# A change to a kernel

A Trainium2 kernel in raw Bass. Each change is traced through the code before it is run; then its result is given, and at the end why.

## The inputs

The reference program's inputs, by name, type and shape:

~~~text
L0_attn_x: float32 [2, 1024, 256]
L0_attn_W_attn: float32 [256, 768]
L0_attn_W_proj: float32 [256, 256]
L0_attn_lambda_q1: float32 [256]
L0_attn_lambda_k1: float32 [256]
L0_attn_lambda_q2: float32 [256]
L0_attn_lambda_k2: float32 [256]
L0_ffn_W_syn: float32 [1024, 256]
L0_ffn_b_syn: float32 [1024]
L0_ffn_W_out: float32 [256, 1024]
L0_ffn_b_out: float32 [256]
L0_ffn_gamma: float32 [256]
L0_ffn_beta: float32 [256]
L1_attn_Wq: float32 [256, 2048]
L1_attn_Wk: float32 [256, 2048]
L1_attn_Wv: float32 [256, 2048]
L1_attn_Wo: float32 [2048, 256]
L1_attn_bo: float32 [256]
L1_ffn_w1: float32 [256, 256]
L1_ffn_w3: float32 [256, 256]
L1_ffn_w2: float32 [256, 256]
L1_ffn_wr: float32 [8, 256]
~~~

## The kernel

This version passes the check below. Parts that the changes do not touch are left out, as marked.

~~~python
import math
from contextlib import ExitStack
import concourse.bass as bass
from concourse import mybir
F32 = mybir.dt.float32
F32R = mybir.dt.float32r
U32 = mybir.dt.uint32
ALU = mybir.AluOpType
ACT = mybir.ActivationFunctionType
AX = mybir.AxisListType
P = 128
EPS = 1e-5
LAMBDA_INIT = 0.8 - 0.6 * math.exp(-0.3 * 0)
def as_f32(ap):
    return ap.bitcast(F32)
class Dims:
    def __init__(self, x, w_syn, wq):
        self.B, self.S, self.E = x.shape
        self.TOK = self.B * self.S
        self.NT = self.TOK // P
        self.CH = 512
        self.TPC = self.CH // P
        self.NC = self.TOK // self.CH
        self.KT = self.E // P
        self.H = 16
        self.HD = self.E // self.H
        self.G = 4
        self.NG = self.H // self.G * self.B
        self.N = w_syn.shape[0]
        self.INNER = wq.shape[1]
        self.NCH = self.INNER // P
class Store:
# ... lines 33 to 35 left out
    def sb(self, name, shape, dt=F32):
        return self.ctx.enter_context(self.nc.sbuf_tensor(f"{self.stage}_{name}", shape, dt))
    def ps(self, name, shape):
        return self.ctx.enter_context(self.nc.psum_tensor(f"{self.stage}_{name}", shape, F32))
    def sem(self, name):
        s = self.ctx.enter_context(self.nc.semaphore(f"{self.stage}_{name}"))
        self.sems.append(s.num)
        return s
# ... lines 44 to 52 left out
    def link(ins):
        done[0] += 1
        ins.then_inc(sem, 1)
        eng.wait_ge(sem, done[0])
    return link
class NormWork:
    def __init__(self, st, tiles, tag=""):
# ... lines 60 to 64 left out
        self.t0 = st.sb("t0" + tag, [P, tiles])
# ... lines 66 to 70 left out
        ins = nc.vector.bn_stats(w.stats[:, j, :], x)
    link(ins)
    for j in range(len(tiles)):
        ins = nc.vector.bn_aggr(w.mv[:, j, :], w.stats[:, j, :])
# ... lines 75 to 98 left out
        ins = nc.tensor.matmul(out, a, b, start=first and n == 0, stop=last and n == len(terms) - 1)
    return ins
def stage_qkv(nc, d, io, keep, scratch):
    with ExitStack() as ctx:
        st = Store(nc, ctx, "qkv")
        X, ident, kst = keep["X"], keep["ident"], keep["kst"]
        q_dram, vall = scratch["qk"], keep["v"]
        w_raw = st.sb("w_raw", [P, d.KT, 3 * d.E])
        w_hi = st.sb("w_hi", [P, d.KT, 3 * d.E], F32R)
        w_lo = st.sb("w_lo", [P, d.KT, 3 * d.E], F32R)
        NQ = 2 * d.E // P
        qk_lo = keep["qk_lo"]
# ... lines 111 to 117 left out
        row = st.sb("row", [1, P])
# ... lines 119 to 131 left out
        v_ps, v_ok, v_init, pad_ok = (st.sem(n) for n in ("v_ps", "v_ok", "v_init", "pad_ok"))
        id_ok, stack_in = st.sem("id_ok"), st.sem("stack_in")
        HD2 = d.HD // 2
        scale = float(HD2) ** -0.5
        x_tiles = io["L0_attn_x"].rearrange("b (t p) e -> p (b t) e", p=P)
        def halves(k, part):
            src = w_raw[:, k, 0:2 * d.E].rearrange("p (a z h e) -> p z h a e", a=2, z=2, e=HD2)[:, part]
            return [src] + [x[:, k, part * d.E:(part + 1) * d.E].rearrange("p (h a e) -> p h a e", a=2, e=HD2)
                            for x in (w_hi, w_lo)]
        with nc.Block() as block:
            @block.sync
            def _(sp):
                for c in range(d.NC):
                    sl = slice(c * d.TPC, (c + 1) * d.TPC)
                    sp.dma_start(X[:, sl, :], x_tiles[:, sl, :]).then_inc(x_in[c], 16)
# ... lines 147 to 153 left out
                for c in range(d.NC):
                    b, t0 = c * d.CH // d.S, c * d.CH % d.S
                    for j in range(NQ):
                        sp.wait_ge(qk_lo_ok, NQ * c + j + 1)
                        sp.wait_ge(qk_hi_ok, NQ * c + j + 1)
                        for part, src in ((0, qk_hi), (1, qk_lo)):
                            sp.dma_start(q_dram[part, b, P * j:P * (j + 1), t0:t0 + d.CH],
                                         as_f32(src[:, c % 2, j, :])).then_inc(qk_out[c % 2], 16)
                    if c == d.S // d.CH - 1:
                        sp.wait_ge(pad_ok, 2 * len(kst))
                        for i in range(d.S // d.CH):
                            sp.wait_ge(qk_out[i], 32 * NQ)
                        load_stack(d, keep, scratch, 0, sp, stack_in)
                sp.wait_ge(stack_in, 16 * STACK_LOADS)
            @block.gpsimd
            def _(pool):
                link = chain(pool, gp)
                link(nc.gpsimd.memset(ident[:], 0.0))
                nc.gpsimd.affine_select(out=ident[:], in_=ident[:], compare_op=ALU.not_equal, fill=1.0, base=0,
# ... lines 173 to 179 stand in the diff
                    nc.gpsimd.memset(as_f32(kst[i // 2][rows, :, :]), 1.0).then_inc(pad_ok, 1)
                    pool.wait_ge(pad_ok, i + 1)
            @block.vector
            def _(dve):
                link = chain(dve, dv)
                def normal(c):
                    dve.wait_ge(x_in[c], 16)
                    norm_stats(nc, dve, link, w[c % 2], [X[:, d.TPC * c + j, :] for j in range(d.TPC)], c // 2 + 1)
# ... lines 188 to 192 left out
                def low(c):
                    for k in range(d.KT):
                        dve.wait_ge(hi_ok, d.KT * c + k + 1)
                        nc.vector.tensor_tensor(xt_lo[:, c % 2, k, :], ps_t[:, k, :],
                                                as_f32(xt_hi[:, c % 2, k, :]), ALU.subtract).then_inc(lo_ok, 1)
                def low_qk(c):
                    for j in range(NQ):
# ... lines 200 to 207 left out
                        else:
                            nc.vector.tensor_tensor(qk_lo[:, c % 2, j, :], ps_q[:, j, :],
                                                    as_f32(qk_hi[:, c % 2, j, :]), ALU.subtract).then_inc(qk_lo_ok, 1)
# ... lines 211 to 215 left out
                nc.vector.reduce_sum(lam[0:1, 0:2], lam_pr[:], AX.X).then_inc(dots, 1)
                for k in range(d.KT):
                    dve.wait_ge(w_hi_ok, k + 1)
                    for part in range(2):
                        src, hi, lo = halves(k, part)
                        for a in range(2):
                            nc.vector.tensor_tensor(lo[:, :, a], src[:, :, a], as_f32(hi)[:, :, a], ALU.subtract)
                    nc.vector.tensor_tensor(w_lo[:, k, 2 * d.E:], w_raw[:, k, 2 * d.E:], as_f32(w_hi[:, k, 2 * d.E:]),
                                            ALU.subtract).then_inc(w_lo_ok, 1)
# ... lines 225 to 230 left out
                nc.vector.tensor_scalar(r[:, 0], r[:, 0], scale, None, ALU.mult).then_inc(row_ok, 1)
# ... lines 232 to 241 left out
            def _(act):
                def high(c):
                    for k in range(d.KT):
# ... lines 245 to 247 left out
                        nc.scalar.activation(xt_hi[:, c % 2, k, :], ps_t[:, k, :], ACT.Copy).then_inc(hi_ok, 1)
                norm_root(nc, act, w[0], 1)
                act.wait_ge(w_in, 16)
                for k in range(d.KT):
# ... lines 252 to 254 left out
                    nc.scalar.activation(w_hi[:, k, 2 * d.E:], w_raw[:, k, 2 * d.E:], ACT.Copy).then_inc(w_hi_ok, 1)
# ... lines 256 to 258 left out
                for c in range(d.NC):
# ... lines 260 to 263 left out
                    for j in range(NQ):
# ... lines 265 to 267 left out
                        nc.scalar.activation(qk_hi[:, c % 2, j, :], ps_q[:, j, :], ACT.Copy,
                                             scale=qs[:, 0:1] if j < NQ // 2 else 1.0).then_inc(qk_hi_ok, 1)
                    if c + 1 < d.NC:
                        high(c + 1)
                    for j in range(2):
                        act.wait_ge(v_ps, 2 * c + j + 1)
                        if c == 0:
                            act.wait_ge(v_init, 1)
                        t = d.TPC * c + 2 * j
                        nc.scalar.activation(vall[:, t:t + 2, :, 0:d.HD],
                                             ps_v[:, j, :, :].rearrange("p t (h e) -> p t h e", e=d.HD),
                                             ACT.Copy).then_inc(v_ok, 1)
            @block.tensor
            def _(pe):
# ... lines 282 to 296 left out
                for c in range(d.NC):
                    pe.wait_ge(lo_ok, d.KT * (c + 1))
                    for j in range(NQ):
                        if c >= 1:
                            pe.wait_ge(qk_lo_ok, NQ * (c - 1) + j + 1)
                        for k in range(d.KT):
                            cols = slice(j * P, (j + 1) * P)
# ... lines 304 to 321 left out
ROW2 = 64
def load_stack(d, keep, scratch, g, sp, sem):
    b, h0 = g // (d.NG // d.B), g % (d.NG // d.B) * d.G
    qst, kst = keep["qst"][g % len(keep["qst"])], keep["kst"][g % len(keep["kst"])]
    for base, dst, parts in ((0, qst, (0, 1, 0)), (d.E, kst, (0, 0, 1))):
        for n, part in enumerate(parts):
            src = scratch["qk"][part, b, base + h0 * d.HD:base + (h0 + d.G) * d.HD, :]\
                .rearrange("(j r e) t -> r e j t", r=2, e=d.HD)
            for r in range(2):
                row = ROW2 * r + n * d.HD
                sp.dma_start(as_f32(dst[row:row + d.HD, :, :]), src[r]).then_inc(sem, 16)
def stage_attention(nc, d, io, keep, scratch):
    with ExitStack() as ctx:
        st = Store(nc, ctx, "att")
        AO, ident, qst, kst, tern, sc, vall = (keep[n] for n in ("AO", "ident", "qst", "kst", "tern", "sc", "v"))
        NS = d.S // P
        NB = d.S // d.CH
        HD, G = d.HD, d.G
        PAIRS = G // 2
        RING = len(qst)
        PR = 6
# ... lines 343 to 355 stand in the diff
        ps_s = st.ps("ps_s", [P, BANKS, d.CH])
        ps_m = st.ps("ps_m", [P, 2, 2, d.CH])
        ps_o = st.ps("ps_o", [P, d.CH])
        load = [st.sem(f"load{i}") for i in range(RING)]
        nm_in = [st.sem(f"nm_in{i}") for i in range(2)]
        gp = st.sem("gp")
# ... lines 362 to 387 stand in the diff
            for c in range(2):
                slot = 2 * (u + LAG) + (0 if u % NS == 0 else c)
# ... lines 390 to 397 stand in the diff
                def load_group(g):
                    if g >= RING:
                        sp.wait_ge(sc_ps, PAIRS * SPG * (g - RING + 1))
# ... lines 401 to 468 stand in the diff
                        rows = slice(ROW2 * r, ROW2 * r + 3 * HD + 2)
                        ins = nc.tensor.matmul(ps_s[:, (n + r) % BANKS, :], kst[g % RING][rows, j, s * P:(s + 1) * P],
                                               qst[g % RING][rows, j, t * d.CH:(t + 1) * d.CH], start=True, stop=True)
                    ins.then_inc(sc_ps, 1)
                def value_half(u, c):
                    g, t, s = u // SPG, u // NS, u % NS
                    b, h0 = g // (d.NG // d.B), g % (d.NG // d.B) * G
                    pe.wait_ge(exp_ok, G * (u + 1))
                    if s == 0 and c == 0 and t:
                        pe.wait_ge(o_rd, t)
                    if s == 0 and c:
                        return
                    cols = slice(c * HALF, (c + 1) * HALF) if s else slice(0, d.CH)
                    for h in range(G):
                        ins = nc.tensor.matmul(ps_o[32 * h:32 * h + 32, cols], vall[:, NS * b + s, h0 + h, :],
                                               prob[:, u % PR, h, cols], start=s == 0,
                                               stop=s == NS - 1 and c == 1)
                    ins.then_inc(pv_ok, 1 if s else 2)
# ... lines 487 to 517 stand in the diff
                        if u < STEPS:
                            score_pair(u, j)
                        for x in todo[:1]:
                            side_unit(*x)
# ... lines 522 to 524 left out
                    for x in todo:
                        side_unit(*x)
            @block.scalar
# ... lines 528 to 549 stand in the diff
                        if j == 0 and u >= PR:
                            act.wait_ge(pv_ok, 2 * (u - PR + 1))
                        act.wait_ge(sc_ps, PAIRS * u + j + 1)
                        for r in range(2):
                            nc.scalar.activation(prob[:, u % PR, 2 * j + r, :], ps_s[:, (n + r) % BANKS, :],
                                                 ACT.Exp).then_inc(exp_ok, 1)
                    last = u - LAG
                    if last > 0 and last % NS == NS - 1:
# ... lines 558 to 590 stand in the diff
                                                ALU.mult).then_inc(m_rd, 1)
def stage_mlp(nc, d, io, keep):
# ... lines 593 to 599 stand in the diff
        TPC = d.TPC
        ROUNDS = 4
        AIM = KEEP - 4.0
# ... lines 603 to 605 left out
        Z = st.sb("z", [P, d.NT, d.N])
        ws_t = st.sb("ws_t", [P, d.KT * d.N], F32R)
        wo_t = st.sb("wo_t", [P, d.KT * d.N])
# ... lines 609 to 612 left out
        ones = st.sb("ones", [P, P])
# ... lines 614 to 640 left out
        ps_t = st.ps("ps_t", [P, d.KT, d.CH])
        ps_p = st.ps("ps_p", [P, 2, d.CH])
        ps_z = st.ps("ps_z", [P, 2, d.N])
# ... lines 644 to 650 stand in the diff
        zvar, zroot, lev_ok, cnt_ok = (st.sem(n) for n in ("zvar", "zroot", "lev_ok", "cnt_ok"))
        flag_ok, any_ps, hid_ok, o_ps, o_rd = (st.sem(n) for n in ("flag_ok", "any_ps", "hid_ok", "o_ps", "o_rd"))
        xb_ok, y_ok, x_ok = st.sem("xb_ok"), st.sem("y_ok"), st.sem("x_ok")
        ring = []
        for s in range(d.NC + DEPTH - 1):
            for j0 in (0, 2):
                ring += [(kind, TPC * c + j) for kind, c in (("h", s - 3), ("z", s)) for j in (j0, j0 + 1)
# ... lines 658 to 665 left out
        with nc.Block() as block:
            @block.sync
            def _(sp):
                sp.dma_start(wp[:], io["L0_attn_W_proj"].rearrange("(k p) n -> p k n", p=P)).then_inc(w_in[0], 16)
                sp.dma_start(below[:, 0, :], io["L0_ffn_b_syn"].rearrange("(a n) -> a n", a=1)
                             .to_broadcast([P, d.N])).then_inc(w_in[1], 16)
                for i, name in enumerate(("b_out", "gamma", "beta")):
                    src = io["L0_ffn_" + name].rearrange("(a n) -> a n", a=1)
                    sp.dma_start(vecs[:, i, :], src.to_broadcast([P, d.E])).then_inc(w_in[2], 16)
# ... lines 675 to 682 stand in the diff
                pool.wait_ge(w_in[2], 48)
                for s in range(d.NC + DEPTH - 1):
                    enter, _, _, leave = steps(s)
# ... lines 686 to 704 left out
            def _(dve):
# ... lines 706 to 719 left out
                def low(c):
                    for k in range(d.KT):
                        dve.wait_ge(hi_ok, d.KT * c + k + 1)
                        nc.vector.scalar_tensor_tensor(out=xt_lo[:, k, :], in0=ps_t[:, k, :], scalar=sc[:, 0:1],
                                                       in1=as_f32(xt_hi[:, k, :]), op0=ALU.mult,
                                                       op1=ALU.subtract).then_inc(lo_ok, 1)
# ... lines 726 to 735 left out
                def first_level(c):
# ... lines 737 to 740 left out
                    nc.vector.tensor_scalar(nlev[:, cs], lev[:, cs], -1.0, None, ALU.mult).then_inc(lev_ok, 1)
# ... lines 742 to 747 left out
                def next_level(c, r):
# ... lines 749 to 775 left out
                    nc.vector.tensor_scalar(nlev[:, cs], LEV, -1.0, None, ALU.mult).then_inc(lev_ok, 1)
# ... lines 777 to 826 left out
                def closed(c):
# ... lines 828 to 833 left out
                    if c == d.NC - 1:
# ... lines 835 to 839 left out
                        nc.vector.tensor_tensor(X[:, sl, :], X[:, sl, :], y[:], ALU.add).then_inc(x_ok, 1)
                residual(0)
                for s in range(d.NC + DEPTH):
# ... lines 843 to 855 left out
                    if s == 0:
                        dve.wait_ge(bs_h, 1)
                        nc.vector.tensor_tensor(bs_lo[:], below[:, 0, :], as_f32(bs_hi[:]), ALU.subtract)\
                            .then_inc(bs_ok, 1)
# ... lines 860 to 901 left out
            def _(act):
                def evacuate(items):
                    for kind, i in items:
                        n = ring.index((kind, i))
                        act.wait_ge(ring_ps, n + 1)
                        src = ps_z[:, n % 2, :]
                        if kind == "z":
                            dst = Z[:, i, :]
                        else:
                            dst = ht[:, i % TPC, :]
                            if i >= TPC:
                                act.wait_ge(o_ps, i - TPC + 1)
                        nc.scalar.activation(dst, src, ACT.Copy).then_inc(ring_rd, 1)
                def counts(c, r):
                    act.wait_ge(lev_ok, ROUNDS * c + r + 1)
                    for j in range(TPC):
# ... lines 918 to 921 left out
                        nc.scalar.activation(junk[:, n % 2, :], Z[:, t, :], ACT.Sign, bias=nlev[:, t:t + 1],
                                             accum_out=sgn[:, t:t + 1]).then_inc(cnt_ok, 1)
                def attended(c):
                    for k in range(d.KT):
# ... lines 926 to 928 left out
                        nc.scalar.activation(at[:, k, :], ps_t[:, k, :], ACT.Copy).then_inc(at_ok, 1)
                def high(c):
                    for k in range(d.KT):
                        act.wait_ge(t_ps, d.KT * c + k + 1)
                        if c:
                            act.wait_ge(ring_ps, nth("z", TPC * c - 1))
                        nc.scalar.activation(xt_hi[:, k, :], ps_t[:, k, :], ACT.Copy, scale=sc[:, 0:1])\
# ... lines 936 to 942 stand in the diff
                    enter, count, _, leave = steps(s)
                    def pair(kind, c, j):
                        if c is not None:
                            evacuate([(kind, TPC * c + j), (kind, TPC * c + j + 1)])
# ... lines 947 to 953 left out
                    pair("z", enter, 0)
                    pair("h", leave, 2)
# ... lines 956 to 961 stand in the diff
                        counts(count, 3)
                    if enter is not None and enter + 1 < d.NC:
# ... lines 964 to 971 left out
            def _(pe):
# ... lines 973 to 994 left out
                def turn(c):
                    pe.wait_ge(xn_ok, c + 1)
                    for k in range(d.KT):
                        for j in range(TPC):
                            ins = nc.tensor.transpose(ps_t[:, k, j * P:(j + 1) * P],
                                                      XN[:, TPC * c + j, k * P:(k + 1) * P], ident[:])
                        ins.then_inc(t_ps, 1)
                def expand(t):
# ... lines 1003 to 1009 stand in the diff
                    for n in range(NH):
                        cols = slice(n * d.CH, (n + 1) * d.CH)
                        for k in range(d.KT):
                            x, w = slice(j * P, (j + 1) * P), slice(k * d.N + n * d.CH, k * d.N + (n + 1) * d.CH)
                            mm_split(nc, dst[:, cols], xt_hi[:, k, x], xt_lo[:, k, x], ws_t[:, w], None, k == 0,
                                     False)
                        nc.tensor.matmul(dst[:, cols], share[:], bs_hi[:, cols], start=False, stop=False)
                        ins = nc.tensor.matmul(dst[:, cols], share[:], bs_lo[:, cols], start=False, stop=True)
                    ins.then_inc(ring_ps, 1)
                def turn_hidden(t):
                    dst = slot("h", t)
                    pe.wait_ge(hid_ok, t + 1)
                    for n in range(NN):
                        ins = nc.tensor.transpose(dst[:, n * P:(n + 1) * P], hid[:, t % 2, n * P:(n + 1) * P],
                                                  ident[:])
                    ins.then_inc(ring_ps, 1)
# ... lines 1026 to 1032 stand in the diff
                    elif j >= 2 and c + DEPTH - 1 < d.NC:
                        pe.wait_ge(o_rd, t - 1)
                    for n in range(NN):
                        ins = nc.tensor.matmul(out_bank(t), ht[:, t % TPC, n * P:(n + 1) * P],
                                               wo_t[:, n * d.E:(n + 1) * d.E], start=n == 0, stop=n == NN - 1)
                    ins.then_inc(o_ps, 1)
                def any_row(c, outputs):
                    pe.wait_ge(on, 1)
                    pe.wait_ge(flag_ok, c + 1)
                    if outputs:
# ... lines 1043 to 1049 stand in the diff
                    if enter is not None:
                        turn(enter)
                    if leave is not None:
# ... lines 1053 to 1059 left out
                        turn_hidden(TPC * leave + 3)
                    for j in (0, 1):
                        if leave is not None:
# ... lines 1063 to 1068 stand in the diff
                        reduce(TPC * leave + 2)
                    if enter is not None and enter + 1 < d.NC:
                        project(enter + 1)
# ... lines 1072 to 1090 left out
def stage_keys(nc, d, io, keep):
    with ExitStack() as ctx:
        st = Store(nc, ctx, "key")
        X, ident = keep["X"], keep["ident"]
# ... lines 1095 to 1115 left out
        ones = st.sb("ones", [P, P])
# ... lines 1117 to 1121 left out
        ps_s = st.ps("ps_s", [P, d.CH])
# ... lines 1123 to 1131 left out
        s_ok, v_ps, bd_ok, bd_h, bd_l, m_ps, m_ok = (
            st.sem(n) for n in ("s_ok", "v_ps", "bd_ok", "bd_h", "bd_l", "m_ps", "m_ok"))
# ... lines 1134 to 1425 left out
        st = Store(nc, ctx, "qry")
        X, ident = keep["X"], keep["ident"]
# ... lines 1428 to 1580 left out
def stage_routed(nc, d, io, keep, out):
    with ExitStack() as ctx:
        st = Store(nc, ctx, "rt")
        X, ident = keep["X"], keep["ident"]
        NE = io["L1_ffn_wr"].shape[0]
        TPC = d.TPC
# ... lines 1587 to 1625 left out
        HALVES = TPC // 2
        with nc.Block() as block:
# ... lines 1628 to 1765 left out
            def _(pe):
# ... lines 1767 to 1800 left out
                def layer1(c):
# ... lines 1802 to 1806 left out
                    for m in range(d.KT):
                        for k in range(d.KT):
                            cols = slice(k * d.E + m * P, k * d.E + (m + 1) * P)
# ... lines 1810 to 1812 left out
                def layer2(c):
                    pe.wait_ge(hl_ok, d.KT * (c + 1))
                    for j in range(HALVES):
                        if c:
                            pe.wait_ge(h2_ok, HALVES * (c - 1) + j + 1)
# ... lines 1818 to 1825 left out
                def add_up(c):
                    pe.wait_ge(g_ok, 1)
                    pe.wait_ge(w2_ok, 1)
                    pe.wait_ge(h2_ok, HALVES * (c + 1))
# ... lines 1830 to 1863 left out
def two_layers(nc, io, out):
    d = Dims(io["L0_attn_x"], io["L0_ffn_W_syn"], io["L1_attn_Wq"])
    with ExitStack() as ctx:
        keep = {
            "X": ctx.enter_context(nc.sbuf_tensor("residual", [P, d.NT, d.E], F32)),
            "ident": ctx.enter_context(nc.sbuf_tensor("ident", [P, P], F32)),
        }
        with ExitStack() as att:
            scratch = {
                "qk": nc.dram_tensor("qk_parts", [2, d.B, 2 * d.E, d.S], F32).ap(),
                "qk_out": [att.enter_context(nc.semaphore(f"qk_out{i}")) for i in range(2)],
# ... lines 1875 to 1880 stand in the diff
                    keep[name] = [stacks.enter_context(nc.sbuf_tensor(f"{name}{i}", [P, d.G // 2, d.S], F32R))
                                  for i in range(3)]
                keep["qk_lo"] = stacks.enter_context(nc.sbuf_tensor("qk_lo", [P, 2, 2 * d.E // P, d.CH], F32R))
                keep["v"] = stacks.enter_context(nc.sbuf_tensor("v_rows", [P, d.NT, d.H, 32], F32))
                stage_qkv(nc, d, io, keep, scratch)
                stage_attention(nc, d, io, keep, scratch)
            stage_mlp(nc, d, io, keep)
        with ExitStack() as lin:
            def sb(name, shape, dt=F32):
                return lin.enter_context(nc.sbuf_tensor("lin_" + name, shape, dt))
# ... lines 1891 to 1898 left out
def kernel(**inputs):
# ... lines 1900 to 1904 left out
    for name in INS:
        a = np.ascontiguousarray(inputs[name])
        arrays[name] = a
        io[name] = nc.dram_tensor(name, a.shape, mybir.dt.from_np(a.dtype), kind="ExternalInput").ap()
    shape = arrays["L0_attn_x"].shape
# ... lines 1910 to 1913 left out
~~~

## The check

Each version is built for the chip and then run in the instruction-level simulator with its race detector on. The run must end, and the outputs must be finite and agree with the reference within bounds. A version can fail by a data race, a semaphore race, a deadlock, NaN or inf, wrong values, a read of memory that it has not written, or a refusal by the build. The simulator fills memory that was never written with NaN and refuses most reads of bytes that still belong to an earlier tile.

## Change 1, to the kernel above

~~~diff
--- before.py
+++ after.py
@@ -173,7 +173,7 @@
                                         pattern=[[-1, P]], channel_multiplier=1).then_inc(id_ok, 1)
                 pool.wait_ge(id_ok, 1)
                 link(nc.gpsimd.memset(vall[:], 0.0))
-                nc.gpsimd.memset(vall[:, :, :, d.HD:d.HD + 1], 1.0).then_inc(v_init, 1)
+                nc.gpsimd.memset(vall[:, :, :, d.HD:d.HD + 1], 1.0 / (1.0 - LAMBDA_INIT)).then_inc(v_init, 1)
                 pool.wait_ge(v_init, 1)
                 for i in range(2 * len(kst)):
                     rows = slice(ROW2 * (i % 2) + 32, ROW2 * (i % 2) + 64)
@@ -343,13 +343,13 @@
         LEAD = 5
         LAG = 2
         HALF = d.CH // 2
-        SUM_AT, TURN_AT = 17, (32, 37)
+        SUM_AT = 20
+        HM = PAIRS * d.TPC * NB
+        NR = G * d.TPC
         prob = st.sb("prob", [P, PR, G, d.CH])
-        mx = st.sb("mx", [P, 2, 2, PAIRS * NS * NB])
-        nm = st.sb("nm", [P, G * NS])
-        nmt = st.sb("nmt", [P, G * NS])
-        nm_hi = st.sb("nm_hi", [P, 2, G * NS], F32R)
-        nm_lo = st.sb("nm_lo", [P, 2, G * NS], F32R)
+        mx = st.sb("mx", [P, 2, 2, HM])
+        nm = st.sb("nm", [P, NR])
+        nm_hl = st.sb("nm_hl", [NR, 2, 2, P], F32R)
         osb = st.sb("osb", [P, NB, d.CH])
         rs = st.sb("rs", [P, NB, d.TPC * G])
         BANKS = 3
@@ -362,26 +362,28 @@
         m_ps, m_rd, nm_ok = st.sem("m_ps"), st.sem("m_rd"), st.sem("nm_ok")
         sc_ps, exp_ok, pv_ok = st.sem("sc_ps"), st.sem("exp_ok"), st.sem("pv_ok")
         o_rd, dv = st.sem("o_rd"), st.sem("dv")
-        spare = prob[:].rearrange("p r h t -> p (r h t)").rearrange("p (i n) -> p i n", n=d.KT * d.N)
-        ones = spare[:, 4, 0:P]
+        w_raw = as_f32(keep["qk_lo"][:]).rearrange("p i j n -> p i (j n)")
+        ones = st.sb("ones", [P, P])
         abs_sum = st.sb("abs_sum", [P, 2])
         lim = st.sb("lim", [P, 2, 2])
         wt_in = [st.sem(f"wt_in{i}") for i in range(2)]
-        ones_ok, sum_ok, sum_ps, sc_ok, tern_ok, tern_ps, tern_rd = (
-            st.sem(n) for n in ("ones_ok", "sum_ok", "sum_ps", "sc_ok", "tern_ok", "tern_ps", "tern_rd"))
-        lim_ok, cmp_ok = st.sem("lim_ok"), st.sem("cmp_ok")
-        TB = d.KT * d.N // d.CH
+        ones_ok, sum_ok, sum_ps, sc_ok, lim_ok, half_ok = (
+            st.sem(n) for n in ("ones_ok", "sum_ok", "sum_ps", "sc_ok", "lim_ok", "half_ok"))
         SPG = NS * NB
-        MPG = PAIRS * NS * NB
-        STEPS = SPG * d.NG
-        NMD = 16
+        HALVES = NB * d.NG
+        STEPS = NS * HALVES
+        NMD = 4
         END = STEPS + LAG + 4
         side = {u: [] for u in range(-1, END)}
-        for g in range(d.NG):
-            for m in range(MPG):
-                side[max(-1, SPG * (g - 1) - LEAD + m // PAIRS)].append(("max", g, m))
-            for t in range(NB):
-                side[NS * (NB * g + t + 1) + LAG + 2].append(("out", g, t))
+        for v in range(HALVES):
+            for m in range(HM):
+                u = max(-1, NS * (v - 1) - LEAD + m // PAIRS)
+                side[u].append(("max", v, m))
+                if v and m == 1:
+                    side[u].append(("nm", v - 1, 0))
+        side[NS * (HALVES - 1) - LEAD].append(("nm", HALVES - 1, 0))
+        for v in range(HALVES):
+            side[NS * (v + 1) + LAG + 2].append(("out", v, 0))
         items = [x for u in side for x in side[u]]
         values = {}
         for u in range(STEPS):
@@ -390,8 +392,8 @@
                 values.setdefault(slot, []).append((u, c))
         def loaded(g):
             return 16 * STACK_LOADS * (g // RING + (0 if g % RING == 0 else 1))
-        def place(kind, g, m):
-            return items.index((kind, g, m)) + 1
+        def place(kind, v):
+            return items.index((kind, v, 0)) + 1
         with nc.Block() as block:
             @block.sync
             def _(sp):
@@ -401,68 +403,72 @@
                     load_stack(d, keep, scratch, g, sp, load[g % RING])
                 for i in range(2):
                     sp.wait_ge(scratch["qk_out"][i], 16 * (2 * d.E // P) * d.NC)
+                load_group(1)
                 for i, name in enumerate(("W_syn", "W_out")):
-                    sp.dma_start(spare[:, i, :].rearrange("p (a n) -> p a n", n=d.E if i == 0 else d.N),
+                    sp.dma_start(w_raw[:, i, :].rearrange("p (a n) -> p a n", n=d.E if i == 0 else d.N),
                                  io["L0_ffn_" + name].rearrange("(a p) n -> p a n", p=P)).then_inc(wt_in[i], 16)
-                load_group(1)
-                for g in range(d.NG):
-                    sp.wait_ge(nm_ok, g + 1)
-                    for n, src in enumerate((nm_hi, nm_lo)):
-                        for r in range(2):
-                            row = ROW2 * r + 3 * HD + n
-                            dst = qst[g % RING][row:row + 1, :, :].rearrange("p h (t q j) -> p (h t) q j", q=4, j=32)
-                            for q in range(4):
-                                cols = slice(32 * q + PAIRS * NS * r, 32 * q + PAIRS * NS * (r + 1))
-                                sp.dma_start(as_f32(dst[:, :, q]), as_f32(src[cols, g % 2, :]))\
-                                    .then_inc(nm_in[g % 2], 16)
-                    if g + 2 < d.NG:
+                for v in range(HALVES):
+                    g, t = v // NB, v % NB
+                    sp.wait_ge(m_rd, place("nm", v))
+                    for r in range(2):
+                        for j in range(PAIRS):
+                            row, q = ROW2 * r + 3 * HD, d.TPC * (PAIRS * r + j)
+                            dst = qst[g % RING][row:row + 2, j, t * d.CH:(t + 1) * d.CH]
+                            src = nm_hl[q:q + d.TPC, v % 2, :, :]
+                            sp.dma_start(as_f32(dst.rearrange("n (q c) -> n q c", c=P)),
+                                         as_f32(src.rearrange("q n c -> n q c"))).then_inc(nm_in[v % 2], 16)
+                    if t == NB - 1 and g + 2 < d.NG:
                         load_group(g + 2)
             @block.gpsimd
             def _(pool):
                 link = chain(pool, gp)
-                nc.gpsimd.memset(ones, 1.0).then_inc(ones_ok, 1)
+                nc.gpsimd.memset(ones[:], 1.0).then_inc(ones_ok, 1)
+                link(nc.gpsimd.tensor_copy(keep["ident_b"][:], ident[:]))
                 pool.wait_ge(sc_ok, 1)
                 link(nc.gpsimd.tensor_scalar(lim[:, 0, :], sc[:], 1e-8, 0.5, ALU.add, ALU.mult))
                 nc.gpsimd.tensor_scalar(lim[:, 1, :], lim[:, 0, :], -1.0, None, ALU.mult).then_inc(lim_ok, 1)
                 pool.wait_ge(lim_ok, 1)
-                link(nc.gpsimd.tensor_scalar(spare[:, 2, :], spare[:, 1, :], lim[:, 0, 1:2], None, ALU.is_gt))
-                link(nc.gpsimd.tensor_scalar(spare[:, 3, :], spare[:, 1, :], lim[:, 1, 1:2], None, ALU.is_lt))
-                pool.wait_ge(cmp_ok, 4)
-                for i, c in ((0, 4), (1, 2)):
-                    nc.gpsimd.tensor_tensor(spare[:, i, :], spare[:, c, :], spare[:, c + 1, :], ALU.subtract)\
-                        .then_inc(tern_ok, 1)
-                    pool.wait_ge(tern_ok, i + 1)
+                for i in range(2):
+                    link(nc.gpsimd.tensor_scalar(tern[:, i, :], w_raw[:, i, :], lim[:, 0, i:i + 1], None, ALU.is_gt))
+                    nc.gpsimd.tensor_scalar(w_raw[:, i, :], w_raw[:, i, :], lim[:, 1, i:i + 1], None, ALU.is_lt)\
+                        .then_inc(half_ok, 1)
+                    pool.wait_ge(half_ok, i + 1)
+                    link(nc.gpsimd.tensor_tensor(tern[:, i, :], tern[:, i, :], w_raw[:, i, :], ALU.subtract))
             @block.tensor
             def _(pe):
                 done = [0]
-                def side_unit(kind, g, m):
+                def side_unit(kind, v, m):
                     n = done[0]
                     done[0] += 1
+                    g = v // NB
                     if n >= 2:
                         pe.wait_ge(m_rd, n - 1)
                     if kind == "max":
-                        j, t, half = m // (NS * NB), m // NB % NS, m % NB
-                        if m == 0 and g:
+                        j, t, half = m // (d.TPC * NB), v % NB * d.TPC + m // NB % d.TPC, m % NB
+                        if m == 0 and g and v % NB == 0:
                             pe.wait_ge(load[g % RING], loaded(g))
                         for r in range(2):
                             rows = slice(ROW2 * r, ROW2 * r + 3 * HD)
                             ins = nc.tensor.matmul(ps_m[:, n % 2, r, :], qst[g % RING][rows, j, t * P:(t + 1) * P],
                                                    kst[g % RING][rows, j, half * d.CH:(half + 1) * d.CH],
                                                    start=True, stop=True)
-                        ins.then_inc(m_ps, 1)
+                    elif kind == "nm":
+                        pe.wait_ge(nm_ok, v + 1)
+                        ins = nc.tensor.transpose(ps_m[0:NR, n % 2, 0, 0:P], nm[:], ident[:])
                     else:
-                        pe.wait_ge(o_rd, NB * g + m + 1)
+                        pe.wait_ge(o_rd, v + 1)
                         for j in range(d.TPC):
                             ins = nc.tensor.transpose(ps_m[:, n % 2, 0, j * P:(j + 1) * P],
-                                                      osb[:, m, j * P:(j + 1) * P], ident[:])
-                        ins.then_inc(m_ps, 1)
+                                                      osb[:, v % NB, j * P:(j + 1) * P], ident[:])
+                    ins.then_inc(m_ps, 1)
                 def score_pair(u, j):
                     g, t, s = u // SPG, u // NS % NB, u % NS
                     n = G * u + 2 * j
-                    if u % SPG == 0 and j == 0:
-                        pe.wait_ge(nm_in[g % 2], 16 * NMD * (g // 2 + 1))
+                    if s == 0 and j == 0:
+                        v = u // NS
+                        pe.wait_ge(nm_in[v % 2], 16 * NMD * (v // 2 + 1))
                     if n == 0:
-                        pe.wait_ge(tern_rd, 2 * TB)
+                        pe.wait_ge(sc_ok, 1)
                     else:
                         pe.wait_ge(exp_ok, n + 2 - BANKS)
                     for r in range(2):
@@ -487,31 +493,11 @@
                 def weight_sum():
                     pe.wait_ge(ones_ok, 1)
                     pe.wait_ge(sum_ok, 2)
-                    nc.tensor.matmul(ps_s[:, 0, 0:2], ones, abs_sum[:], start=True, stop=True).then_inc(sum_ps, 1)
-                def turn_weight(i, k):
-                    n = TB * i + k
-                    pe.wait_ge(tern_ok, i + 1)
-                    pe.wait_ge(sc_ok, 1)
-                    if n >= BANKS:
-                        pe.wait_ge(tern_rd, n - BANKS + 1)
-                    for j in range(d.TPC):
-                        q = d.TPC * k + j
-                        if i == 0:
-                            m, a = q // (d.N // P), q % (d.N // P)
-                            src = spare[:, 0, a * d.E + m * P:a * d.E + (m + 1) * P]
-                        else:
-                            a, m = q // d.KT, q % d.KT
-                            src = spare[:, 1, m * d.N + a * P:m * d.N + (a + 1) * P]
-                        ins = nc.tensor.transpose(ps_s[:, n % BANKS, j * P:(j + 1) * P], src, ident[:])
-                    ins.then_inc(tern_ps, 1)
-                prologue = {SUM_AT: weight_sum}
-                for i in range(2):
-                    for k in range(TB):
-                        prologue[TURN_AT[i] + k] = lambda i=i, k=k: turn_weight(i, k)
+                    nc.tensor.matmul(ps_s[:, 0, 0:2], ones[:], abs_sum[:], start=True, stop=True).then_inc(sum_ps, 1)
                 for n, x in enumerate(side[-1]):
                     side_unit(*x)
-                    if n in prologue:
-                        prologue[n]()
+                    if n == SUM_AT:
+                        weight_sum()
                 for u in range(END):
                     todo = side[u]
                     for j in range(PAIRS):
@@ -528,22 +514,10 @@
             def _(act):
                 for i in range(2):
                     act.wait_ge(wt_in[i], 16)
-                    nc.scalar.activation(spare[:, 2 + i, :], spare[:, i, :], ACT.Abs, accum_out=abs_sum[:, i:i + 1])\
-                        .then_inc(sum_ok, 1)
+                    nc.scalar.activation(prob[:, PR - 2 + i].rearrange("p h t -> p (h t)"), w_raw[:, i, :], ACT.Abs,
+                                         accum_out=abs_sum[:, i:i + 1]).then_inc(sum_ok, 1)
                 act.wait_ge(sum_ps, 1)
                 nc.scalar.activation(sc[:], ps_s[:, 0, 0:2], ACT.Copy, scale=1.0 / (d.N * d.E)).then_inc(sc_ok, 1)
-                act.wait_ge(lim_ok, 1)
-                for j, sign in ((4, 1.0), (5, -1.0)):
-                    nc.scalar.activation(spare[:, j, :], spare[:, 0, :], ACT.Sign, bias=lim[:, 1, 0:1], scale=sign)\
-                        .then_inc(cmp_ok, 1)
-                for j in (4, 5):
-                    act.wait_ge(cmp_ok, j - 3)
-                    nc.scalar.activation(spare[:, j, :], spare[:, j, :], ACT.Relu).then_inc(cmp_ok, 1)
-                for n in range(2 * TB):
-                    act.wait_ge(tern_ps, n + 1)
-                    k = n % TB
-                    nc.scalar.activation(tern[:, n // TB, k * d.CH:(k + 1) * d.CH], ps_s[:, n % BANKS, :], ACT.Copy)\
-                        .then_inc(tern_rd, 1)
                 for u in range(END):
                     for j in range(PAIRS if u < STEPS else 0):
                         n = G * u + 2 * j
@@ -558,33 +532,32 @@
                         t = last // NS
                         act.wait_ge(pv_ok, 2 * (last + 1))
                         if t >= NB:
-                            act.wait_ge(m_rd, place("out", t // NB - 1, t % NB))
+                            act.wait_ge(m_rd, place("out", t - NB))
                         nc.scalar.activation(osb[:, t % NB, :], ps_o[:], ACT.Copy).then_inc(o_rd, 1)
             @block.vector
             def _(dve):
                 link = chain(dve, dv)
-                def finish_max(g):
-                    link(nc.vector.tensor_reduce(nm[:], mx[:, g % 2].rearrange("p r (c b) -> p (r c) b", b=NB),
-                                                 AX.X, ALU.max, negate=True))
-                    link(nc.vector.transpose(nmt[:], nm[:]))
-                    if g >= 2:
-                        dve.wait_ge(nm_in[g % 2], 16 * NMD * (g // 2))
-                    link(nc.vector.tensor_copy(nm_hi[:, g % 2, :], nmt[:]))
-                    nc.vector.tensor_tensor(nm_lo[:, g % 2, :], nmt[:], as_f32(nm_hi[:, g % 2, :]),
-                                            ALU.subtract).then_inc(nm_ok, 1)
-                for n, (kind, g, m) in enumerate(items):
+                for n, (kind, v, m) in enumerate(items):
                     dve.wait_ge(m_ps, n + 1)
                     if kind == "max":
-                        nc.vector.reduce_max(mx[:, g % 2, :, m], ps_m[:, n % 2], AX.X).then_inc(m_rd, 1)
-                        if m == MPG - 1:
+                        nc.vector.reduce_max(mx[:, v % 2, :, m], ps_m[:, n % 2], AX.X).then_inc(m_rd, 1)
+                        if m == HM - 1:
                             dve.wait_ge(m_rd, n + 1)
-                            finish_max(g)
+                            nc.vector.tensor_reduce(nm[:], mx[:, v % 2].rearrange("p r (c b) -> p (r c) b", b=NB),
+                                                    AX.X, ALU.max, negate=True).then_inc(nm_ok, 1)
+                    elif kind == "nm":
+                        src = ps_m[0:NR, n % 2, 0, 0:P]
+                        if v >= 2:
+                            dve.wait_ge(nm_in[v % 2], 16 * NMD * (v // 2))
+                        link(nc.vector.tensor_copy(nm_hl[:, v % 2, 0, :], src))
+                        nc.vector.tensor_tensor(nm_hl[:, v % 2, 1, :], src, as_f32(nm_hl[:, v % 2, 0, :]),
+                                                ALU.subtract).then_inc(m_rd, 1)
                     else:
-                        b, h0, t0 = g // (d.NG // d.B), g % (d.NG // d.B) * G, m * d.TPC
+                        g, t = v // NB, v % NB
+                        b, h0, t0 = g // (d.NG // d.B), g % (d.NG // d.B) * G, t * d.TPC
                         o = ps_m[:, n % 2, 0, :].rearrange("p (j h e) -> p j h e", h=G, e=32)
-                        r = rs[:, m, :].rearrange("p (j h) -> p j h", h=G)
+                        r = rs[:, t, :].rearrange("p (j h) -> p j h", h=G)
                         link(nc.vector.reciprocal(r, o[:, :, :, HD]))
-                        link(nc.vector.tensor_scalar(r, r, 1.0 - LAMBDA_INIT, None, ALU.mult))
                         dst = AO[:, b * NS + t0:b * NS + t0 + d.TPC, h0 * HD:(h0 + G) * HD]
                         nc.vector.tensor_tensor(dst.rearrange("p j (h e) -> p j h e", e=HD), o[:, :, :, 0:HD],
                                                 r.unsqueeze(3).to_broadcast([P, d.TPC, G, HD]),
@@ -593,7 +566,7 @@
     with ExitStack() as ctx:
         st = Store(nc, ctx, "mlp")
         X, AO, ident, sc = (keep[n] for n in ("X", "AO", "ident", "sc"))
-        tern = keep["tern"]
+        tern, ident_b = keep["tern"], keep["ident_b"]
         KEEP = max(1, int(d.N * (1.0 - 0.9)))
         NN = d.N // P
         NH = d.N // d.CH
@@ -644,7 +617,8 @@
         w_in = [st.sem(f"w_in{i}") for i in range(3)]
         dv, on = st.sem("dv"), st.sem("on")
         gp = st.sem("gp")
-        bs_h, bs_ok, ws_ok, wo_ok = (st.sem(n) for n in ("bs_h", "bs_ok", "ws_ok", "wo_ok"))
+        bs_h, bs_ok, ws_ps, ws_ok, wo_ps, wo_ok = (
+            st.sem(n) for n in ("bs_h", "bs_ok", "ws_ps", "ws_ok", "wo_ps", "wo_ok"))
         at_ps, at_ok, pr_ps, xn_ok, t_ps, hi_ok, lo_ok = (
             st.sem(n) for n in ("at_ps", "at_ok", "pr_ps", "xn_ok", "t_ps", "hi_ok", "lo_ok"))
         ring_ps, ring_rd = st.sem("ring_ps"), st.sem("ring_rd")
@@ -675,8 +649,6 @@
             @block.gpsimd
             def _(pool):
                 link = chain(pool, gp)
-                nc.gpsimd.tensor_copy(wo_t[:], tern[:, 1, :]).then_inc(wo_ok, 1)
-                pool.wait_ge(wo_ok, 1)
                 link(nc.gpsimd.memset(ones[:], 1.0))
                 link(nc.gpsimd.iota(iota_i[:], pattern=[[1, 8]], base=0, channel_multiplier=0))
                 nc.gpsimd.memset(as_f32(share[:]), 1.0 / P).then_inc(on, 1)
@@ -936,7 +908,9 @@
                             .then_inc(hi_ok, 1)
                 attended(0)
                 norm_root(nc, act, w1, 1)
-                nc.scalar.activation(ws_t[:], tern[:, 0, :], ACT.Copy).then_inc(ws_ok, 1)
+                for k in range(d.KT):
+                    act.wait_ge(ws_ps, k + 1)
+                    nc.scalar.activation(ws_t[:, k * d.N:(k + 1) * d.N], ps_z[:, k, :], ACT.Copy).then_inc(ws_ok, 1)
                 act.wait_ge(w_in[1], 16)
                 nc.scalar.activation(bs_hi[:], below[:, 0, :], ACT.Copy).then_inc(bs_h, 1)
                 for s in range(d.NC + DEPTH - 1):
@@ -956,6 +930,10 @@
                     if count is not None:
                         counts(count, 2)
                     pair("z", enter, 2)
+                    if s < 2:
+                        act.wait_ge(wo_ps, s + 1)
+                        nc.scalar.activation(wo_t[:, s * d.N:(s + 1) * d.N], ps_p[:].rearrange("p a n -> p (a n)"),
+                                             ACT.Copy).then_inc(wo_ok, 1)
                     if enter is not None and enter + 1 < d.NC:
                         attended(enter + 1)
                     if count is not None:
@@ -1003,7 +981,7 @@
                     c, j = t // TPC, t % TPC
                     pe.wait_ge(lo_ok, d.KT * (c + 1))
                     if t == 0:
-                        pe.wait_ge(ws_ok, 1)
+                        pe.wait_ge(ws_ok, d.KT)
                         pe.wait_ge(bs_ok, 1)
                         pe.wait_ge(on, 1)
                     dst = slot("z", t)
@@ -1026,7 +1004,7 @@
                 def reduce(t):
                     pe.wait_ge(ring_rd, nth("h", t))
                     if t == 0:
-                        pe.wait_ge(wo_ok, 1)
+                        pe.wait_ge(wo_ok, 2)
                     c, j = t // TPC, t % TPC
                     if j < 2 and c:
                         pe.wait_ge(o_rd, TPC * c)
@@ -1043,7 +1021,24 @@
                         pe.wait_ge(o_rd, outputs)
                     nc.tensor.matmul(ps_p[:, 0, d.E:d.E + 1], ones[:], flag[:, 0:1], start=True, stop=True)\
                         .then_inc(any_ps, 1)
+                def turn_syn():
+                    for k in range(d.KT):
+                        for a in range(NN):
+                            ins = nc.tensor.matmul(ps_z[:, k, a * P:(a + 1) * P],
+                                                   tern[:, 0, a * d.E + k * P:a * d.E + (k + 1) * P], ident_b[:],
+                                                   start=True, stop=True)
+                        ins.then_inc(ws_ps, 1)
+                def turn_out(half):
+                    if half:
+                        pe.wait_ge(wo_ok, half)
+                    for q in range(2 * d.TPC):
+                        a, m = (2 * d.TPC * half + q) // d.KT, q % d.KT
+                        ins = nc.tensor.matmul(ps_p[:, q // d.TPC, q % d.TPC * P:(q % d.TPC + 1) * P],
+                                               tern[:, 1, m * d.N + a * P:m * d.N + (a + 1) * P], ident_b[:],
+                                               start=True, stop=True)
+                    ins.then_inc(wo_ps, 1)
                 attended(0)
+                turn_syn()
                 project(0)
                 for s in range(d.NC + DEPTH - 1):
                     enter, _, settles, leave = steps(s)
@@ -1063,6 +1058,8 @@
                             reduce(TPC * leave + j)
                         if enter is not None:
                             expand(TPC * enter + j + 2)
+                    if s < 2:
+                        turn_out(s)
                     if enter is not None and enter + 1 < d.NC:
                         attended(enter + 1)
                     if leave is not None:
@@ -1875,6 +1872,7 @@
             }
             keep["AO"] = att.enter_context(nc.sbuf_tensor("att_out", [P, d.NT, d.E], F32))
             keep["tern"] = att.enter_context(nc.sbuf_tensor("ternary", [P, 2, d.KT * d.N], mybir.dt.bfloat16))
+            keep["ident_b"] = att.enter_context(nc.sbuf_tensor("ident_b", [P, P], mybir.dt.bfloat16))
             keep["sc"] = att.enter_context(nc.sbuf_tensor("weight_scales", [P, 2], F32))
             with ExitStack() as stacks:
                 for name in ("qst", "kst"):
~~~

### Trace

1. Hunks in order.
- qkv Pool: the ones column of `vall` becomes 1/(1−LAMBDA_INIT).
- Attention setup: `mx` shrinks; `nm` is [P,NR]; `nm_hl` [NR,2,2,P] replaces `nmt`, `nm_hi`, `nm_lo`; `w_raw` aliases `qk_lo`; `ones` gets its own tensor; `half_ok` is new; the side schedule runs per half v with an "nm" item.
- SP: `load_group(1)` moves ahead of the weight loads; four maxima DMAs per half.
- Pool: `ident_b` copy; ternary weights written straight to `tern`.
- PE: "nm" transpose through `ps_m`; `turn_weight` gone.
- ACT: Abs output goes to `prob` slots 4 and 5; Sign, Relu and `tern_rd` gone.
- DVE: `finish_max` replaced; the 1−λ multiply dropped.
- MLP: weights turned through `ps_z` and `ps_p`; `ws_ps`, `wo_ps` new; `wo_ok` now from ACT.
- `two_layers`: `ident_b` allocated.

2. Sizes. The old code fixes NS = 8, NB = 2 (its 32-column block transpose has PAIRS·NS·2 = 32). `vall` and the 64-row stacks fit HD = 16, so E = 256 and KT = 2. Six old `spare` slots in 12288 `prob` elements give KT·N = 2048, N = 1024. Now HM = 16, NR = 16, NMD = 4, which equals r × j = 2·2 DMAs per half.

3. Schedule. In `side[-1]`, v=0 gives 16 maxima. v=1 has u = −5+m//2, so m = 0..9 land there, with nm(0) after m=1: 27 items. `SUM_AT = 20` is reached. v=1 ends at u=2; nm(1) sits at u=3, after v=2's m=0,1; score half 1 begins at u=8. The last half's maxima end at u = 8v−6 and its nm is at 8v−5. Every nm follows its maxima. The last out item is at STEPS+4, below END = STEPS+6.

4. Does `nm`, a single buffer, get overwritten early? The v+1 reduction follows max(v+1,15), which follows nm(v) in `items`. There DVE did `dve.wait_ge(m_ps, n + 1)`, so the PE transpose had finished. The unlinked reduction is also ordered: PE takes `pe.wait_ge(nm_ok, v + 1)` before that transpose, so `mx` is free by then too.

5. Layout: m = 8j+2tt+half, so the reduction column is 8r+4j+tt, equal to `q = TPC*(PAIRS*r+j)` plus tt. Transposed, row q+tt holds 128 tokens, and destination column t·512+tt·128+c is the same token. `kst` rows 48..63 of each half were set to 1 and loads cover rows 0..47, so the hi and lo rows are added.

6. Semaphores. Each item raises `m_rd` once, so `place("nm", v)` is its exact count. DVE waits 64·(v//2) before reusing `nm_hl[v%2]`: v=2 waits 64, all of v=0. PE waits 64·(v//2+1): v=1 waits 64 on `nm_in[1]`. The v+2 DMAs cannot start until v's have landed, since DVE's wait stands between.

7. Can SP stall the ring? After v=2g+1 it calls `load_group(g+2)`, waiting `sc_ps` 32g for g≥1, i.e. scores through group g−1, ending at u=16g−1. The next maxima DMA is needed at u=16g+16. No cycle. Maxima writes for group g follow that slot's load wait, so old scores are done; while half 0 is scored, the other half's columns are disjoint.

8. The new DMA source: `nm_hl[q:q + d.TPC, v % 2, :, :]` with `"q n c -> n q c"`. Its dim 0 steps 128 elements inside a partition and dim 1 steps four partitions. The Trainium skill (DMA: Bandwidth & Descriptors) says that on the chip an SBUF-side pattern stepping partitions in a later dim builds and runs but mis-addresses, since the partition comes from dim 0 alone. The row of `nm_hl` is 512 elements, so the chip would read past the tensor in that partition. Under flat indexing it reads rows q..q+3 as intended. The skill places the fault in silicon and says such a pattern builds; it does not say which reading the simulator takes. This stays open.

9. Weights. SP waits `qk_out[i]` ≥ 64·NC: each chunk gives 128, over NC/2 chunks per semaphore. So the `qk_lo` stores are finished before `w_raw` is overwritten, and [2,4,512] flattens to 2×2048. Pool writes in place only after `sc_ok`, which follows ACT's Abs reads through `sum_ok` and `sum_ps`. `half_ok` orders is_lt before the subtract and `link` orders is_gt. All of it is SBUF, legal for GpSimd. 1, 0 and −1 are exact in bf16.

10. Removed waits: `tern_rd` held the first score off `ps_s`; `pe.wait_ge(sc_ok, 1)` now covers the one earlier reader of bank 0. `prob` slots 4 and 5 are rewritten by the same ACT queue, after `sum_ps`.

11. Denominator: 1.25·sum, reciprocal 0.8/sum, the old product. The "nm" PSUM operand is one PSUM input plus one SBUF input, allowed on VectorE. `ps_m` reuse waits `m_rd` n−1.

12. `turn_syn`: 8 matmuls per k fill `ps_z[:, k]`, two banks; each start clears bits, not data, as the PSUM page has it, and nothing accumulates. Column k·1024+a·128 matches the old order. It waits on nothing, so `project(0)` and the norm behind it proceed. `expand(0)` waits `ws_ok` 2 before reusing `ps_z`.

13. `turn_out(0)` writes both `ps_p` banks. Could `residual(0)` still be reading `ps_t` when `turn(0)` writes it? `turn(0)` waited `xn_ok` 1, downstream of that residual. Could `turn_out(1)` overwrite before ACT copies? ACT copies `wo_t` before its `attended(1)`, and `project(1)` consumes `at`; its wait line is left out. At s=1 `turn(1)` waits `xn_ok` 2 and `turn_out(1)` waits `wo_ok` 1. `reduce(0)` at s=3 waits `wo_ok` 2. Flat q·128 matches `wo_t`.

14. Space: `ones` +512, `nm_hl` 2048 against 512, `ident_b` +256, `mx`, `nm` and `nmt` −448: about 1.9 KB more. With two batches the large attention tensors come to about 188 KiB of 208. The MLP stage gains only 256 bytes, its total not formable here.

15. Weighing: ordering, counts and values close. The riskiest new access is the `nm_hl` source. Its buffer reuse is closed by `dve.wait_ge(nm_in[v % 2], 16 * NMD * (v // 2))`, while its address shape would go wrong on silicon and is harmless under flat indexing. Since the check is a build and a simulation, and no printed line refuses the pattern, a pass is the likelier forecast; otherwise the first failure would be the over-run past `nm_hl` or a refusal of that pattern.

Verdict before the run: it passes the check (chance of passing: 64 in 100).

### Result

The version was refused by the build.

~~~text
AssertionError: Cannot rearrange SBTensorHandle or PSumTensorHandle across different partitions
  line 1909, in kernel: two_layers(nc, io, out)
  line 1884, in two_layers: stage_attention(nc, d, io, keep, scratch)
  line 398, in stage_attention: @block.sync
  line 419, in _: as_f32(src.rearrange("q n c -> n q c"))).then_inc(nm_in[v % 2], 16)
~~~

## Trying a fix

Step 8 found it: line 419's "q n c -> n q c" on `nm_hl` moves partitions off dim 0, and the build refuses it. A repair must keep q first: one DMA per n, as the old loop did, with `NMD` raised to 2·2·2 = 8.

~~~diff
--- before.py
+++ after.py
@@ -373,5 +373,5 @@
         HALVES = NB * d.NG
         STEPS = NS * HALVES
-        NMD = 4
+        NMD = 8
         END = STEPS + LAG + 4
         side = {u: [] for u in range(-1, END)}
@@ -414,8 +414,9 @@
                         for j in range(PAIRS):
                             row, q = ROW2 * r + 3 * HD, d.TPC * (PAIRS * r + j)
-                            dst = qst[g % RING][row:row + 2, j, t * d.CH:(t + 1) * d.CH]
-                            src = nm_hl[q:q + d.TPC, v % 2, :, :]
-                            sp.dma_start(as_f32(dst.rearrange("n (q c) -> n q c", c=P)),
-                                         as_f32(src.rearrange("q n c -> n q c"))).then_inc(nm_in[v % 2], 16)
+                            for n in range(2):
+                                dst = qst[g % RING][row + n:row + n + 1, j, t * d.CH:(t + 1) * d.CH]
+                                src = nm_hl[q:q + d.TPC, v % 2, n, :]
+                                sp.dma_start(as_f32(dst.rearrange("p (q c) -> p q c", c=P)), as_f32(src))\
+                                    .then_inc(nm_in[v % 2], 16)
                     if t == NB - 1 and g + 2 < d.NG:
                         load_group(g + 2)
~~~

Each source is now [4, 128] with the partition in dim 0, and each destination is [1, 4, 128], the shape pairing that the old code used. Eight DMAs raise `nm_in` by 128 per half, and both waits scale with `NMD`. Space does not change. The remaining risk is a later fault that the refusal hid, most likely in the MLP stage, whose waits on `ps_p` are partly left out. Chance of passing: 83 in 100.

The patched version passed the check.

The pass confirms that putting q first and counting eight DMAs per half answers the refusal, and that nothing it hid fails the check; the patched version was not run on a chip. The patch cures the fault for the check and keeps the per-half maxima. It gives up the saving in maxima DMAs: two halves now issue 16 per group, as many as before the change. No other printed SBUF view needs mending.

## Why change 1 failed

The rule is the builder's: in raw Bass, a view of an SBUF or PSUM tensor handle may not be rearranged so that its partition axis leaves the front. The DMA page of the Trainium skill points the same way, since the DGE takes the partition from dim 0 only. Before the change, `src[cols, g % 2, :]` sent the hi and lo parts from two tensors in separate DMAs, so no source had to be rearranged.

On a chip. The build refuses this version, so no program exists and nothing reaches a chip.

The trace in hindsight. Step 8 found the right line and the right objection, then left it open, and step 15 turned that into a pass because "no printed line refuses the pattern". It named a refusal only as the other outcome. Step 8's "dim 1 steps four partitions" is also loose: that axis has four entries, one partition apart. Step 8 gives the DMA page's "Builds and runs" faithfully, since `q` is here a non-leading dim that steps whole partitions, but that was no ground to expect this builder's `rearrange` to accept the pattern. The same entry says that neuron-cc rejects the plain transposed form, which step 8 did not mention. The refusal here is the builder's own assertion.

The printed code gave a further sign: every other printed rearrange of an SBUF or PSUM view leaves its partition axis in front, such as `"p h (t q j) -> p (h t) q j"` in the removed maxima DMA. Patterns that do move the leading axis, as in `x_tiles` and `load_stack`, are on DRAM.

For the failing version, the 27 prologue items of step 3, the `NMD` of 4 in step 2 and the growth of about 1.9 KB in step 14 hold on a recount. In the patched version `NMD` is 8, so the thresholds of 64 in step 6 become 128.

To carry over. When a change rearranges a view of SBUF or PSUM, whether for a DMA or for a compute instruction, check that the partition axis stays first in the result; if hi and lo parts must land in different partitions, check whether the source needs a partition axis moved to get there.
